# A change to a kernel

A Trainium2 kernel in raw Bass. Each change is traced through the code before it is run; then its result is given, and at the end why.

## The inputs

From the reference program:

~~~python
kernel_name = 'mk_flamingo_gated_d2_seqx_r8_9332f6'
~~~

The reference program's inputs, by name, type and shape:

~~~text
x: float32 [16, 128, 128]
ctx_512: float32 [16, 77, 64]
g_xattn: float32 [2]
g_ffn: float32 [2]
L0_xattn_Wq: float32 [128, 128]
L0_xattn_Wkv: float32 [256, 64]
L0_xattn_Wo: float32 [128, 128]
L0_ffn_gate_w: float32 [128, 8]
L0_ffn_w1: float32 [8, 128, 512]
L0_ffn_w2: float32 [8, 512, 128]
L1_xattn_Wq: float32 [128, 128]
L1_xattn_bq: float32 [128]
L1_xattn_Wk: float32 [64, 128]
L1_xattn_bk: float32 [128]
L1_xattn_Wv: float32 [64, 128]
L1_xattn_bv: float32 [128]
L1_xattn_Wo: float32 [128, 128]
L1_xattn_bo: float32 [128]
L1_ffn_Wr: float32 [8, 128]
L1_ffn_br: float32 [8]
L1_ffn_W1: float32 [8, 512, 128]
L1_ffn_b1: float32 [8, 512]
L1_ffn_W2: float32 [8, 128, 512]
L1_ffn_b2: float32 [8, 128]
L1_ffn_gamma: float32 [128]
L1_ffn_beta: float32 [128]
~~~

## The kernel

This version passes the check below. Parts that the changes do not touch are left out, as marked.

~~~python
from contextlib import ExitStack
import concourse.bass as bass
from concourse import mybir
F32 = mybir.dt.float32
I32 = mybir.dt.int32
U32 = mybir.dt.uint32
BF16 = mybir.dt.bfloat16
ALU = mybir.AluOpType
ACT = mybir.ActivationFunctionType
AX = mybir.AxisListType
P = 128
B = 16
D = 128
T = 128
KL = 77
C = 64
H = 16
HD = D // H
E = 8
F = 512
FC = F // P
EPS = 1e-5
SCALE = HD ** -0.5
# ... lines 24 to 26 left out
ROW = D + 1 + 8
NT = 39
UN = 4
G = 4
# ... lines 31 to 35 left out
W = NC * G * KC
VE = 4
ROOM = 4000
L_GROUPS = ((0, 2), (2, 5), (5, 8), (8, 11), (11, 14), (14, 16))
SPREAD = 12
L_LOADS = ((0, 2), (2, 4), (4, 8), (8, 12), (12, 16))
class Step:
    def __init__(self, c, i=None):
        self.c, self.i = c, i
    def back(self, n):
        return Step(self.c - n, self.i)
    def at(self, mult, add=0):
        v = self.c * mult + add
        return v if self.i is None else self.i * (UN * mult) + v
    def lap(self, n, mult, add=0):
        v = (self.c // n) * mult + add
        return v if self.i is None else self.i * (UN // n * mult) + v
    def slot(self, n):
        return self.c % n
class Stage:
    def __init__(self, sem, n, every=1, base=0):
        self.sem, self.n, self.every, self.base = sem, n, every, base
    def wait(self, eng, b, k=None):
        v = b.lap(self.every, self.n, self.base + (self.n if k is None else k))
        if not isinstance(v, int) or v > self.base:
            eng.wait_ge(self.sem, v)
# ... lines 62 to 67 left out
    def wait(self, eng, b):
        r = b.slot(UN)
        v = b.lap(UN, self.per, self.per + self.done[r])
        if not isinstance(v, int) or v > self.done[r]:
            eng.wait_ge(self.sems[r], v)
# ... lines 73 to 75 left out
def build(nc, a, out):
    ctx = ExitStack()
    with ctx:
        def sb(name, shape, dt=F32):
            return ctx.enter_context(nc.sbuf_tensor(name, shape, dt))
        def sem(name):
            return ctx.enter_context(nc.semaphore(name))
        x = sb("x", [P, B * D])
        xfa = sb("xfa", [P, B, ROW])
        wa1 = sb("wa1", [P, E * F])
        wa2 = sb("wa2", [P, E * F])
        wb1 = sb("wb1", [P, E * F])
        wb2 = sb("wb2", [P, E * F])
# ... lines 89 to 106 left out
        xn = [sb(f"xn{r}", [P, D]) for r in range(2)]
        xnT = sb("xnT", [P, T])
        stats = [sb(f"stats{r}", [P, 6]) for r in range(2)]
        mv = sb("mv", [P, UN, 2])
        rstd = sb("rstd", [P, 4, 2])
        mx = [sb(f"mx{r}", [P, H]) for r in range(2)]
        mxp = [sb(f"mxp{r}", [P, P], BF16) for r in range(2)]
        fstats = sb("fstats", [P, 2, 6])
        fmv = sb("fmv", [P, 2, 2])
        frs = sb("frs", [P, 2, 4])
        xfT = sb("xfT", [P, 2 * T])
        lg = sb("lg", [P, 2, E])
# ... lines 119 to 174 left out
        mhalf = sb("mhalf", [P, 4])
# ... lines 176 to 211 left out
        banks = ctx.enter_context(nc.psum_tensor("banks", [P, 8 * 512], F32))
        bank = [banks[:, 512 * i:512 * (i + 1)] for i in range(8)]
        xg_dram = nc.dram_tensor("xg_rows", [E * REGION, ROW], F32, kind="Internal").ap()
        o_dram = [nc.dram_tensor(f"o_rows{l}", [NPAIR + NT * P, D], F32, kind="Internal").ap() for l in range(2)]
        ld = {k: sem("ld_" + k) for k in
# ... lines 217 to 224 left out
        def tell(eng, name):
            eng.sem_inc(told[name], 1)
# ... lines 227 to 237 left out
        ONE = dict(cmb=2, ln1=2, xn=1, t1=1, c1=1, q=1, qe=1, sc=4, mx=2, mp=2, mt=1, mtc=1, st=4, ex=4,
                   pv=2, rc=2, wo=1, x2=1,
                   xt=1, xtc=1, id=3, wc=1, m1=1, act=FC, m2=1, oc=1)
        PAIR = dict(rs1=4, f1=4, rs2=4, f2=2, t2=1, c2=1, lg=1, f3=7, rk=1, f4=3, cu=2)
        both = {k: sem(f"s_{k}") for k in ONE | PAIR}
        per_tile = ("xt", "xtc", "id", "wc", "m1", "act", "m2", "oc")
        layers = [
            {k: Stage(both[k], n, 1, l * n * (NT if k in per_tile else 0 if k == "cmb" else B)) for k, n in ONE.items()}
# ... lines 246 to 251 stand in the diff
        l_nq, l_add = sem("l_nq"), sem("l_add")
        l_nrm, l_gam = sem("l_nrm"), sem("l_gam")
        l_store, l_bet = sem("l_store"), sem("l_bet")
        def rings(name, per, n):
# ... lines 256 to 266 left out
        def seq(b):
            return slice(b.c * D, (b.c + 1) * D)
        def live(b):
            return 0 <= b.c < B
        def steps(step, more=lambda s: None):
            for s in range(B + 2):
                step(Step(s))
# ... lines 274 to 276 left out
        def k_of(l_rows, j):
            lo, hi = l_rows.start // KL, l_rows.stop // KL
            return kz[:, lo:hi, :, j * SL:j * SL + KC], hi - lo
        def k_rows(g):
            return slice(6 * g * KL, min(6 * g + 6, B) * KL)
        def by_group(ap, o):
            return ap[:, :].rearrange("p (g r) -> p g r", g=G)[:, :, o:o + G]
# ... lines 284 to 295 stand in the diff
        def row(v):
            return v.rearrange("(o d) -> o d", o=1)
        LATE = [
            (wq[1][:, :], a["L1_xattn_Wq"]), (wo[1][:, :], a["L1_xattn_Wo"]),
# ... lines 300 to 315 left out
        def _(sp):
            def load(dst, src, key):
                sp.dma_start(dst, src).then_inc(ld[key], 16)
            load(ctx_nat[:, :, :], a["ctx_512"].rearrange("b k c -> k b c"), "ctx")
            load(wkv_nat[:, :, :], a["L0_xattn_Wkv"].rearrange("(s o) c -> o s c", s=2), "w0")
            load(w_nat[:, 0, :], a["L0_xattn_Wq"], "w0")
            load(w_nat[:, 1, :], a["L0_xattn_Wo"], "w0")
            for k in range(4):
                if k == 1:
                    load(g_in[:, 0:2], a["g_xattn"].partition_broadcast(P), "g0")
                    load(g_in[:, 2:4], a["g_ffn"].partition_broadcast(P), "g0")
                    load(gate[0][:, :], a["L0_ffn_gate_w"], "g0")
# ... lines 328 to 342 stand in the diff
                    s = Step(c)
                    S["cmb"].wait(sp, s.back(UN))
                    for k in range(2):
                        sp.dma_start(ob[s.slot(UN)][:, k, :], o_dram[0][k * NTOK + c * T:k * NTOK + (c + 1) * T, :])\
                            .then_inc(s_ob[s.slot(UN)], 16)
            def load_tiles(l):
                S = layers[l]
                hear(sp, f"rowsT{l}")
                for r in range(2):
                    sp.wait_ge(s_sc[r], SC_LAYER * (l + 1))
                sp.wait_ge(s_zero, 16 * E)
                row = sp.alloc_register(f"row{l}")
                def tile(t):
                    S["xt"].wait(sp, t.back(UN))
                    apart(sp)
                    S["id"].wait(sp, t.back(UN))
                    apart(sp)
                    sp.reg_load(row, r_row[0:1, bass.ds(t.at(1), 1)])
# ... lines 361 to 370 stand in the diff
            attention()
            hear(sp, "late")
            layers[1]["ex"].wait(sp, Step(B - 1))
            load(b2_rows.rearrange("p (e f) -> p e f", e=E)[:, :, 0:D], a["L1_ffn_b2"].partition_broadcast(P), "bias")
            load_tiles(1)
            for r in range(UN):
                sp.wait_ge(s_os[1][r], s_os[1].done[r] + 16 * len(range(r, NT, UN)))
            def pair_rows(k, lo, hi):
                return o_dram[1][k * NTOK + lo * T:k * NTOK + hi * T, :].rearrange("(b p) d -> p b d", p=P)
            for g, (lo, hi) in enumerate(L_LOADS):
                for k in range(2):
                    sp.dma_start(obx[:, k, lo:hi, :], pair_rows(k, lo, hi)).then_inc(l_row[g], 16)
            for b in range(0, B, 2):
                sp.wait_ge(l_add, b // 2 + 1)
                sp.wait_ge(l_odd, b // 2 + 1)
                sp.dma_start(out[b:b + 2].rearrange("b p d -> p b d"), res[:, b:b + 2, :]).then_inc(l_store, 16)
            sp.wait_ge(l_store, 16 * B // 2)
        @block.gpsimd
        def _(pool):
# ... lines 390 to 419 left out
            two = of_head[:, 4 * G:6 * G].rearrange("p (g j) -> p g j", g=2)
# ... lines 421 to 450 left out
            def rsqrt(stage_, b, out_, tmp, var, exp_):
                apart(pool)
                pool.tensor_scalar(tmp, var, EPS, None, ALU.add).then_inc(stage_.sem, 1)
                stage_.wait(pool, b, 1)
                pool.tensor_tensor(out_, tmp, exp_, ALU.pow).then_inc(stage_.sem, 1)
            def attention(l):
                S = layers[l]
                def scatter(b, j, ks=(0, 1)):
                    at = b.c - 1 + j
                    for k in ks:
                        pool.indirect_dma_start(
                            out=xg_dram, in_=xfa[:, at, :], in_offset=None,
                            out_offset=bass.IndirectOffsetOnAxis(ap=slots[:, at, k:k + 1], axis=0),
                        ).then_inc(s_sc[b.c // 2 % 2], 16)
                def counted(b):
                    cu = S["cu"]
                    S["rk"].wait(pool, b)
                    pool.tensor_tensor(cum[:, :], cum[:, :], mb[:, 0, :], ALU.add).then_inc(cu.sem, 1)
                    cu.wait(pool, b, 1)
                    pool.tensor_tensor(cum[:, :], cum[:, :], mb[:, 1, :], ALU.add).then_inc(cu.sem, 1)
                def placed_rows(b):
                    S["f4"].wait(pool, b)
                    S["f2"].wait(pool, b)
# ... lines 474 to 492 stand in the diff
                        pool.tensor_tensor(x[:, seq(n)], ob[n.slot(UN)][:, 0, :], x[:, seq(n)], ALU.add)\
                            .then_inc(s_first, 1)
# ... lines 495 to 508 stand in the diff
                        if live_pair(b) and s.c < B:
# ... lines 510 to 529 stand in the diff
            def scatter_tiles(l):
                S = layers[l]
                def tile(t):
                    S["oc"].wait(pool, t)
# ... lines 534 to 559 left out
            for b in range(B):
                pool.wait_ge(l_nrm, b + 1)
                pool.tensor_tensor(nrm[:, b, :], nrm[:, b, :], gam[:, :], ALU.mult).then_inc(l_gam, 1)
                if b % 2:
                    pool.wait_ge(l_gam, b + 1)
                    pool.wait_ge(l_bet, 1)
                    pool.tensor_tensor(res[:, b, :], nrm[:, b, :], x[:, b * D:(b + 1) * D], ALU.add).then_inc(l_odd, 1)
        @block.tensor
        def _(pe):
# ... lines 569 to 573 left out
            def unread(o, n):
                for _ in range(n):
                    mm(o, wide[:, 0:P], wide[:, 0:o.shape[1]])
# ... lines 577 to 591 left out
            def set_up():
# ... lines 593 to 595 left out
                pe.wait_ge(ld["w0"], 16 * 3)
# ... lines 597 to 599 left out
                pe.wait_ge(ld["ctx"], 16)
# ... lines 601 to 621 left out
            def turn(g):
                src = (wb1 if g < E else wb2)[:, g % E * F:(g % E + 1) * F]
# ... lines 624 to 628 left out
            def attention(l):
# ... lines 630 to 637 left out
                def upper_scores(b):
# ... lines 639 to 645 left out
                    S["mx"].wait(pe, b.back(1))
                    scores_for_max(b, (2, 3))
                def lower_scores(b):
                    S["ex"].wait(pe, b.back(1), 2)
                    scores_for_max(b, (0, 1))
                def scores(b):
                    S["mx"].wait(pe, b)
                    S["qe"].wait(pe, Step(min(b.c + 1, B - 1)))
# ... lines 654 to 670 left out
                def weighted(b):
                    S["ex"].wait(pe, b)
# ... lines 673 to 683 left out
                def more_values(s):
                    if late_batch(s.c) is not None:
                        pe.wait_ge(v_kept, late_batch(s.c))
                        if chosen(s):
                            S["f3"].wait(pe, chosen(s), 1)
                        if placed(s):
                            S["f4"].wait(pe, placed(s), 1)
# ... lines 691 to 697 left out
                def logits(b, o):
                    if b.c == 1:
                        pe.wait_ge(ld["g0"], 16 * 3)
                    S["c2"].wait(pe, b)
                    S["f3"].wait(pe, b.back(2), 1)
                    for j in range(2):
                        ins = mm(o[:, LOGITS + E * j:LOGITS + E * (j + 1)], xfT[:, j * P:(j + 1) * P], gate[l][:, :])
                    ins.then_inc(S["lg"].sem, 1)
# ... lines 706 to 711 left out
                def turn_rows(b, o):
                    S["f2"].wait(pe, b)
                    for j in range(2):
                        ins = tr(o[:, j * P:(j + 1) * P], xfa[:, b.c - 1 + j, 0:D], P)
                    ins.then_inc(S["t2"].sem, 1)
                def ranks(b, s):
                    S["f3"].wait(pe, b, 7)
                    S["cu"].wait(pe, b.back(2))
                    S["f4"].wait(pe, b.back(2), 1)
                    if live_pair(s.back(5)):
                        S["c2"].wait(pe, s.back(5))
                    if l == 0 and b.c == 1:
                        hear(pe, "consts")
                    r0, r1 = bank[7][:, 272:280], bank[7][:, 280:288]
                    mm(r0, tri[:, :], mb[:, 0, :], True, False)
                    mm(r0, onesb[:, :], cum[:, :], False, True)
                    mm(r1, tri[:, :], mb[:, 1, :], True, False)
                    mm(r1, onesb[:, :], mb[:, 0, :], False, False)
                    mm(r1, onesb[:, :], cum[:, :], False, True).then_inc(S["rk"].sem, 1)
                def step(s):
                    b1, b2, b3, b4, b5 = (s.back(n) for n in (1, 2, 3, 4, 5))
# ... lines 733 to 743 left out
                    if live(b3):
                        weights(b3)
                    if live(b1):
                        S["c1"].wait(pe, b1)
                        mm(bank[5][:, NC * T:NC * T + P], wq[l][:, :], xnT[:, :]).then_inc(S["q"].sem, 1)
                    if placed(s):
                        ranks(placed(s), s)
                    if s.c == B:
                        logits(THIRD, bank[7])
                    if live(b2):
# ... lines 754 to 764 stand in the diff
                        if l == 0:
                            pe.wait_ge(v_kept, min(s.c + 1, B))
# ... lines 767 to 773 stand in the diff
                            S["f3"].wait(pe, chosen(s), 1)
                        if placed(s):
                            S["f4"].wait(pe, placed(s), 1)
                        turn_rows(b4, bank[7])
                    if live(b1) and b1.c > 0:
                        upper_scores(b1)
# ... lines 780 to 787 stand in the diff
                        tr(bank[1][:, 0:E], wr_nat[:, :], E)
                        say(tr(bank[1][:, E:E + FC * E], b1_in[:, :], FC * E), "gate1")
# ... lines 790 to 800 stand in the diff
                        for b in range(8, 12):
                            vals(1, b, bank[5][:, (b - 8) * NC * G * HD:])
                    else:
                        for g in range(4, 6):
                            turn(g)
                    ranks(LAST, Step(B - 1))
                    for n, counted in enumerate((cum[:, :], mb[:, 0, :], mb[:, 1, :])):
                        ins = mm(bank[6][:, COUNT:COUNT + E], onesb[:, :], counted, n == 0, n == 2)
                    say(ins, f"count{l}")
                    if l == 0:
# ... lines 811 to 818 stand in the diff
                return step, tail
            def experts(l):
                S = layers[l]
                e_reg = [pe.alloc_register(f"expert{l}_{k}") for k in range(UN)]
# ... lines 823 to 825 left out
                def expert_of(t):
                    return pe.snap(e_reg[t.slot(UN)], min_val=0, max_val=(E - 1) * F)
                def step(s):
                    t1, t2 = s.back(1), s.back(2)
# ... lines 830 to 843 left out
                    if tile_live(t2):
                        S["oc"].wait(pe, t2.back(2))
# ... lines 846 to 848 left out
                        for c in range(FC):
                            S["act"].wait(pe, t2, c + 1)
# ... lines 851 to 855 left out
            for l in range(2):
# ... lines 857 to 860 left out
                unread(bank[2 if l == 0 else 4][:, :], 34 if l == 0 else 18)
# ... lines 862 to 866 left out
                    pe.wait_ge(w_copied, 2 * E)
                pipeline(pe, NT, 8, 2, experts(l))
                if l == 0:
# ... lines 870 to 876 stand in the diff
            unread(bank[7][:, :], 14)
            pe.wait_ge(l_spread, 2 * B)
            for b in range(B):
# ... lines 880 to 882 left out
                if b >= 7:
                    mm(o, ident[:, :], xfa[:, b, 0:D], True, False)
                pe.wait_ge(l_row[[b < hi for lo, hi in L_LOADS].index(True)], 32)
# ... lines 886 to 888 left out
        def _(act):
# ... lines 890 to 892 left out
            def masked(l, g, js, src, half=""):
                hear(act, f"k{l}_{g}{half}")
                r = k_rows(g)
                for j in js:
                    dst, n = k_of(r, j)
                    link(act.activation(dst, windows(src[:, :], n), ACT.Identity,
                                        scale=mask[:, j:j + 1], bias=zero_row[:, 0:1]))
                tell(act, f"kza{l}_{g}")
            def set_up():
# ... lines 902 to 905 left out
                act.wait_ge(ld["g0"], 16 * 3)
# ... lines 907 to 918 left out
            def turn(g):
                act.wait_ge(w_turned, g + 1)
                dst = (wa1 if g < E else wa2)[:, g % E * F:(g % E + 1) * F]
                copy(dst, bank[g % 4][:, :]).then_inc(w_copied, 1)
            def attention(l):
                S = layers[l]
                def exps(b, g, n):
                    S["st"].wait(act, b, n)
# ... lines 927 to 937 stand in the diff
                def step(s):
                    b1, b2, b3, b4 = (s.back(n) for n in (1, 2, 3, 4))
                    if l == 1 and UN <= s.c + 3 < B:
                        n = Step(s.c + 3)
                        s_ob.wait(act, n)
                        rows0 = ob[n.slot(UN)][:, 0, :]
                        act.activation(rows0, rows0, ACT.Identity, scale=w01g[:, 2 * n.c:2 * n.c + 1],
                                       bias=zero_row[:, 0:1]).then_inc(s_scaled, 1)
                    if live(s) and s.c == 1:
                        normed(s)
                    if live(b1):
                        S["q"].wait(act, b1)
                        S["st"].wait(act, b3)
                        if l == 0:
                            ins = act.activation(q_s[b1.slot(2)][:, :], bank[5][:, NC * T:NC * T + P], ACT.Copy, scale=SCALE)
                        else:
                            ins = act.activation(q_s[b1.slot(2)][:, :], bank[5][:, NC * T:NC * T + P], ACT.Identity,
                                                 scale=SCALE, bias=bqs[:, :])
# ... lines 956 to 970 stand in the diff
                        if live(s):
                            S["t1"].wait(act, s)
                        exps(b2, 0, 3)
                        exps(b2, 1, 4)
                    if live(s):
# ... lines 976 to 982 stand in the diff
                    if l == 0:
                        masked(1, 0, range(G), bank[3])
                    else:
                        for g in range(4):
                            turn(g)
                    S["t2"].wait(act, LAST)
                    copied(LAST, bank[6])
# ... lines 990 to 1003 left out
            def experts(l):
# ... lines 1005 to 1007 left out
                def step(s):
# ... lines 1009 to 1013 left out
                    if tile_live(t):
# ... lines 1015 to 1017 left out
                        if l == 0:
                            act.activation(hid[:, :], bk[:, :], func).then_inc(S["act"].sem, FC)
                        else:
                            act.reg_load(c_reg[t.slot(UN)], r_col[0:1, bass.ds(t.at(1), 1)])
                            e4 = act.snap(c_reg[t.slot(UN)], min_val=0, max_val=(E - 1) * FC)
                            for c in range(FC):
                                act.activation(hid[:, c * P:(c + 1) * P], bk[:, c * P:(c + 1) * P], func,
                                               bias=b1_cols[:, bass.ds(e4 + c, 1)]).then_inc(S["act"].sem, 1)
# ... lines 1026 to 1042 left out
            for n, (lo, hi) in enumerate(L_GROUPS):
                act.wait_ge(l_mv, hi)
                act.activation(lrs[:, 0, lo:hi], lmv[:, lo:hi, 1], ACT.Sqrt, bias=eps_col[:, 0:1]).then_inc(l_rs, 1)
                act.wait_ge(l_nq, n + 1)
                for b in range(lo, hi):
                    act.activation(nrm[:, b, :], bank[b % 8][:, 0:D], ACT.Identity, scale=lrs[:, 1, b:b + 1],
                                   bias=lrs[:, 3, b:b + 1]).then_inc(l_nrm, 1)
        @block.vector
        def _(_dve):
# ... lines 1052 to 1057 left out
            def masked(g, js, src, half=""):
                hear(dve, f"k0_{g}{half}")
                r = k_rows(g)
                for j in js:
                    dst, n = k_of(r, j)
# ... lines 1063 to 1110 left out
            def norm_stats(stage_, b, src, st_, mv_, k0):
                apart(dve)
                dve.bn_stats(st_, src).then_inc(stage_.sem, 1)
# ... lines 1114 to 1116 left out
            def attention(l):
                S = layers[l]
                def stats_of(n):
                    if l == 1:
                        cm = S["cmb"]
                        if n.c < UN:
                            s_ob.wait(dve, n)
                            dve.scalar_tensor_tensor(x[:, seq(n)], ob[n.slot(UN)][:, 0, :], w01g[:, 2 * n.c:2 * n.c + 1],
                                                     x[:, seq(n)], ALU.mult, ALU.add).then_inc(cm.sem, 1)
# ... lines 1126 to 1128 left out
                        dve.scalar_tensor_tensor(x[:, seq(n)], ob[n.slot(UN)][:, 1, :], w01g[:, 2 * n.c + 1:2 * n.c + 2],
                                                 x[:, seq(n)], ALU.mult, ALU.add).then_inc(cm.sem, 1 if n.c < UN else 2)
                        cm.wait(dve, n, 2)
                    elif n.c % 4 == 0:
                        dve.wait_ge(ld[f"x{n.c // 4}"], 16)
                    S["rs1"].wait(dve, Step((n.c | 1) - UN))
                    norm_stats(S["ln1"], n, x[:, seq(n)], stats[n.slot(2)][:, :], mv[:, n.slot(UN), :], 0)
                def maxima(b):
                    r = b.slot(2)
                    S["mp"].wait(dve, b.back(2))
                    for n, g in enumerate((2, 0)):
                        S["sc"].wait(dve, b, 2 * n + 2)
                        two = banks[:, 512 * g:512 * (g + 2)].rearrange("p (i w) -> p i w", i=2)[:, :, 0:W]
                        dve.tensor_reduce(mx[r][:, G * g:G * (g + 2)].rearrange("p (i j) -> p i j", i=2),
                                          two.rearrange("p i (j k) -> p i j k", j=G), AX.X, ALU.max)\
                            .then_inc(S["mx"].sem, 1)
                    m = mx[r][:, :].rearrange("p (i j) -> p i j", i=G)
                    hi = by_group(mxp[r], 0)
                    S["mx"].wait(dve, b)
# ... lines 1148 to 1153 left out
                def read_logits(b, o):
                    f3, raw = S["f3"], o[:, LOGITS:LOGITS + 2 * E].rearrange("p (j e) -> p j e", j=2)
                    S["lg"].wait(dve, b)
                    if l == 0:
                        dve.tensor_copy(lg[:, :, :], raw).then_inc(f3.sem, 1)
                    else:
                        dve.tensor_tensor(lg[:, :, :], raw, bc3(br[:, :], 2), ALU.add).then_inc(f3.sem, 1)
                def choose(b):
                    f3, first = S["f3"], b.c - 1
                    taken_ = xfa[:, first:first + 2, D + 1:D + 3].bitcast(U32)
                    if l == 0 and b.c == 1:
                        hear(dve, "consts")
                    f3.wait(dve, b, 1)
                    for j in range(2):
                        dve.max(top[:, first + j, :], lg[:, j, :]).then_inc(f3.sem, 1)
                    f3.wait(dve, b, 3)
                    for j in range(2):
                        dve.max_index(xfa[:, first + j, D + 1:D + 9].bitcast(U32), top[:, first + j, :], lg[:, j, :])\
                            .then_inc(f3.sem, 1)
                    f3.wait(dve, b, 5)
                    S["f4"].wait(dve, b.back(2))
                    ohv = oh[:, :, :].rearrange("p (j k) e -> p j k e", k=2)
                    dve.tensor_tensor(ohv, iota8[:, :].unsqueeze(1).unsqueeze(1).to_broadcast([P, 2, 2, E]),
                                      taken_.unsqueeze(3).to_broadcast([P, 2, 2, E]), ALU.is_equal).then_inc(f3.sem, 1)
                    f3.wait(dve, b, 6)
                    S["cu"].wait(dve, b.back(2))
                    dve.tensor_tensor(mb[:, :, :], ohv[:, :, 0, :], ohv[:, :, 1, :], ALU.add).then_inc(f3.sem, 1)
                def read_ranks(b):
                    S["rk"].wait(dve, b)
                    dve.tensor_tensor(rk[:, :, :], bank[7][:, 272:288].rearrange("p (j e) -> p j e", j=2),
                                      bc3(regoff[:, :], 2), ALU.add).then_inc(S["f4"].sem, 1)
                def place(b):
                    f4, c = S["f4"], b.c
                    f4.wait(dve, b, 1)
                    dve.tensor_tensor(pick[:, :, :].rearrange("p (j k) e -> p k j e", k=2),
                                      oh[:, :, :].rearrange("p (j k) e -> p k j e", k=2),
                                      rk[:, :, :].unsqueeze(1).to_broadcast([P, 2, 2, E]), ALU.mult)\
                        .then_inc(f4.sem, 1)
                    f4.wait(dve, b, 2)
                    with nc.allow_low_precision(reason="row numbers, exact in float32 and int32"):
                        dve.tensor_reduce(slots[:, c - 1:c + 1, :].rearrange("p j k -> p (j k)"), pick[:, :, :],
                                          AX.X, ALU.add).then_inc(f4.sem, 1)
                def divided(b, o):
# ... lines 1197 to 1202 left out
                    dve.tensor_tensor(ons[:, :], o[:, 0:T], den[:, :], ALU.mult).then_inc(rc.sem, 1)
                def residual(b):
                    S["wo"].wait(dve, b)
                    dve.scalar_tensor_tensor(x[:, seq(b)], bank[6][:, 2 * T:3 * T], tg[:, l:l + 1], x[:, seq(b)],
                                             ALU.mult, ALU.add).then_inc(S["x2"].sem, 1)
                def row_stats(b):
                    f1 = S["f1"]
                    S["x2"].wait(dve, b)
                    S["f2"].wait(dve, b.back(2))
                    S["rs2"].wait(dve, b.back(2))
                    for j in range(2):
                        dve.bn_stats(fstats[:, j, :], x[:, seq(b.back(1 - j))]).then_inc(f1.sem, 1)
                    for j in range(2):
                        f1.wait(dve, b, j + 1)
                        dve.bn_aggr(fmv[:, j, :], fstats[:, j, :]).then_inc(f1.sem, 1)
                def step(s):
                    b2, b3 = s.back(2), s.back(3)
                    if s.c == 0:
                        stats_of(s)
                        stats_of(Step(1))
                    if live(b2):
# ... lines 1224 to 1241 stand in the diff
                        if live_pair(s.back(5)):
                            S["c2"].wait(dve, s.back(5))
                        values_kept(late_batch(s.c - 1), bank[7][:, 288:])
                    if live(Step(s.c + 2)):
                        stats_of(Step(s.c + 2))
                    if live(b3):
# ... lines 1248 to 1253 stand in the diff
                        place(placed(s))
                    if chosen(s):
                        choose(chosen(s))
                def normalised(b):
                    S["rs2"].wait(dve, b, 2)
                    for j in range(2):
                        dve.tensor_scalar(xfa[:, b.c - 1 + j, 0:D], x[:, seq(b.back(1 - j))], fmv[:, j, 0:1],
# ... lines 1261 to 1274 stand in the diff
                    place(LAST)
                return step, tail
            def route(l):
                tt, ts = dve.tensor_tensor, dve.tensor_scalar
                def total(out_, in_):
                    link(dve.tensor_reduce(out_, in_, AX.X, ALU.add))
# ... lines 1281 to 1284 left out
                link(tt(cmp8[:, :, :], bc3(tE[:, :], E), lt8[:, :, :], ALU.mult))
# ... lines 1286 to 1318 left out
            def experts(l):
                S = layers[l]
                w_reg = [dve.alloc_register(f"w_expert{l}_{k}") for k in range(UN)]
                def step(s):
                    if tile_live(s):
# ... lines 1324 to 1327 left out
                        dve.tensor_copy(w1s[s.slot(2)][:, :], wa1[:, bass.ds(e, F)]).then_inc(S["wc"].sem, 1)
                    t = s.back(1)
                    if tile_live(t):
# ... lines 1331 to 1335 left out
                        dve.tensor_scalar(idf[:, 0:1], xg[r][:, D + 1:D + 2].bitcast(U32), t_e[:, one], float(NTOK),
                                          ALU.not_equal, ALU.mult).then_inc(idt.sem, 1)
                        idt.wait(dve, t, 1)
                        dve.tensor_tensor(idf[:, 1:2], idf[:, 0:1], xg[r][:, D:D + 1], ALU.add).then_inc(idt.sem, 1)
                        idt.wait(dve, t, 2)
                        dve.tensor_scalar(ids[r][:, :], idf[:, 1:2], t_valid[:, one], t_alt[:, one],
                                          ALU.mult, ALU.add).then_inc(idt.sem, 1)
                    t = s.back(2)
                    if tile_live(t):
# ... lines 1345 to 1347 left out
                        o, src = o_sb[t.slot(UN)][:, :], bank[5 + t.slot(2)][:, 0:D]
# ... lines 1349 to 1360 left out
                    if l == 0 and s.c == 8:
                        dve.wait_ge(ld["w1"], 16 * len(LATE))
# ... lines 1363 to 1368 left out
            for l in range(2):
# ... lines 1370 to 1373 left out
                S = layers[l]
                S["f4"].wait(dve, LAST)
                route(l)
                gate_gaps(l)
# ... lines 1378 to 1384 stand in the diff
                pipeline(dve, NT, 8, 2, experts(l))
                if l == 0:
                    kept_from(range(4), bank[3], B + 8)
                    kept_from(range(4, 8), bank[4], B + 12)
                else:
                    xv = x[:, :].rearrange("p (b d) -> p b d", b=B)
                    link(dve.tensor_tensor(xv, xv, bet[:, :].unsqueeze(1).to_broadcast([P, B, D]), ALU.add))
                    dve.sem_inc(l_bet, 1)
            def shift(n):
                lo, hi = L_GROUPS[n]
                dve.wait_ge(l_rs, n + 1)
                dve.reciprocal(lrs[:, 1, lo:hi], lrs[:, 0, lo:hi]).then_inc(l_rec, 1)
                dve.wait_ge(l_rec, n + 1)
                dve.scalar_tensor_tensor(lrs[:, 3, lo:hi], lmv[:, lo:hi, 0], -1.0, lrs[:, 1, lo:hi],
                                         ALU.mult, ALU.mult).then_inc(l_nq, 1)
            def add(b):
                dve.wait_ge(l_gam, b + 1)
                dve.tensor_tensor(res[:, b, :], nrm[:, b, :], x[:, b * D:(b + 1) * D], ALU.add).then_inc(l_add, 1)
# ... lines 1403 to 1442 left out
~~~

## The check

Each version is built for the chip and then run in the instruction-level simulator with its race detector on. The run must end, and the outputs must be finite and agree with the reference within bounds. A version can fail by a data race, a semaphore race, a deadlock, NaN or inf, wrong values, a read of memory that it has not written, or a refusal by the build. The simulator fills memory that was never written with NaN and refuses most reads of bytes that still belong to an earlier tile.

## Change 1, to the kernel above

~~~diff
--- before.py
+++ after.py
@@ -246,6 +246,7 @@
             | {k: Stage(both[k], n, 2, l * n * (B // 2 - (k == "cu"))) for k, n in PAIR.items()}
             for l in range(2)]
         s_scaled, s_first = sem("s_scaled"), sem("s_first")
+        s_alone = sem("s_alone")
         l_row = [sem(f"l_row{g}") for g in range(len(L_LOADS))]
         l_mix, l_spread, l_odd, l_rec = sem("l_mix"), sem("l_spread"), sem("l_odd"), sem("l_rec")
         l_sum, l_mv, l_rs = sem("l_sum"), sem("l_mv"), sem("l_rs")
@@ -284,12 +285,14 @@
         def live_pair(b):
             return b.c % 2 == 1 and live(b)
         def chosen(s):
-            if s.c >= B:
-                return THIRD if s.c == B else None
+            if s.c > B:
+                return None
+            if s.c >= B - 2:
+                return s.back(5) if live_pair(s.back(5)) else None
             return s.back(6) if live_pair(s.back(6)) else None
         def placed(s):
-            if s.c > B:
-                return THIRD
+            if s.c >= B - 1:
+                return s.back(6) if live_pair(s.back(6)) else None
             return s.back(7) if live_pair(s.back(7)) else None
         LAST, PRIOR, THIRD, FOURTH = Step(B - 1), Step(B - 3), Step(B - 5), Step(B - 7)
         LOGITS, COUNT = 2 * T, 2 * T + 2 * E
@@ -328,15 +331,24 @@
                 load(x[:, 4 * k * D:4 * (k + 1) * D].rearrange("p (b d) -> p b d", b=4),
                      a["x"][4 * k:4 * k + 4].rearrange("b p d -> p b d"), f"x{k}")
             def load_rest():
-                load(wa1[:, :].rearrange("p (e f) -> p e f", e=E), a["L0_ffn_w1"].rearrange("e d f -> d e f"), "wa1")
-                load(wa2[:, :].rearrange("p (e c d) -> p e c d", e=E, c=FC),
-                     a["L0_ffn_w2"].rearrange("e (c p) d -> p e c d", p=P), "wa2")
-                with nc.allow_non_contiguous_dma(reason="two biases of 128 numbers, reordered"):
-                    for dst, src in LATE:
-                        load(dst, src, "w1")
-                load(wb1[:, :].rearrange("p (e c d) -> p e c d", e=E, c=FC),
-                     a["L1_ffn_W1"].rearrange("e (c p) d -> p e c d", p=P), "wb1")
-                load(wb2[:, :].rearrange("p (e f) -> p e f", e=E), a["L1_ffn_W2"].rearrange("e d f -> d e f"), "wb2")
+                w1_, w2_ = a["L0_ffn_w1"], a["L0_ffn_w2"].rearrange("e (c p) d -> e p c d", p=P)
+                w3_, w4_ = a["L1_ffn_W1"].rearrange("e (c p) d -> e p c d", p=P), a["L1_ffn_W2"]
+                blocks = lambda w, e: w[:, e * F:(e + 1) * F].rearrange("p (c d) -> p c d", c=FC)
+                pieces = ([lambda e=e: load(wa1[:, e * F:(e + 1) * F], w1_[e], "wa1") for e in range(E)]
+                          + [lambda e=e: load(blocks(wa2, e), w2_[e], "wa2") for e in range(E)]
+                          + [lambda e=e: load(blocks(wb1, e), w3_[e], "wb1") for e in range(E)]
+                          + [lambda e=e: load(wb2[:, e * F:(e + 1) * F], w4_[e], "wb2") for e in range(E)])
+                def late_rows():
+                    with nc.allow_non_contiguous_dma(reason="two biases of 128 numbers, reordered"):
+                        for dst, src in LATE:
+                            load(dst, src, "w1")
+                for c in range(B):
+                    layers[0]["mx"].wait(sp, Step(c))
+                    pieces[2 * c]()
+                    layers[0]["ex"].wait(sp, Step(c))
+                    pieces[2 * c + 1]()
+                    if c == B // 2:
+                        late_rows()
             def attention():
                 S = layers[1]
                 for c in range(B):
@@ -361,10 +373,10 @@
                     r = sp.snap(row, min_val=0, max_val=E * REGION - P)
                     sp.dma_start(xg[t.slot(UN)][:, :], xg_dram[bass.ds(r, P), :]).then_inc(s_xg[l][t.slot(UN)], 16)
                 pipeline(sp, NT, UN, 0, tile)
-            load_rest()
             hear(sp, "rows")
             for e in range(E):
                 sp.dma_start(xg_dram[e * REGION:e * REGION + P, :], zero_row[:, :]).then_inc(s_zero, 16)
+            load_rest()
             load_tiles(0)
             for r in range(UN):
                 sp.wait_ge(s_os[0][r], 16 * len(range(r, NT, UN)))
@@ -474,19 +486,17 @@
                 def deviations(b):
                     S["f1"].wait(pool, b)
                     rsqrt(S["rs2"], b, frs[:, :, 1], frs[:, :, 0], fmv[:, :, 1], mhalf[:, 0:2])
+                    if b is LAST:
+                        pool.sem_inc(S["rs2"].sem, 2)
+                        return
                     S["rs2"].wait(pool, b, 2)
                     pool.tensor_tensor(frs[:, :, 2], fmv[:, :, 0], frs[:, :, 1], ALU.mult).then_inc(S["rs2"].sem, 1)
                     S["rs2"].wait(pool, b, 3)
                     pool.tensor_scalar(frs[:, :, 3], frs[:, :, 2], -1.0, None, ALU.mult).then_inc(S["rs2"].sem, 1)
                 def step(s):
                     b4, b8, b9 = (s.back(n) for n in (4, 8, 9))
-                    if live_pair(b4):
+                    if live_pair(b4) and live(s):
                         deviations(b4)
-                    if s.c == B:
-                        placed_rows(FOURTH.back(2))
-                        scatter(FOURTH.back(2), 1)
-                    if s.c == B + 1:
-                        scatter(FOURTH, 1)
                     if l == 1 and UN <= s.c + 3 < B:
                         n = Step(s.c + 3)
                         pool.wait_ge(s_scaled, n.c - UN + 1)
@@ -495,14 +505,24 @@
                     if live(s) and s.c % 2 == 0:
                         rs, of = S["rs1"], Step(s.c + 1)
                         eps_, r_, q_, nq = (rstd[:, k, :] for k in range(4))
-                        two = mv[:, s.slot(UN):s.slot(UN) + 2, :]
+                        S["xn"].wait(pool, s.back(1))
+                        if l == 1 and s.c == 0:
+                            S["ln1"].wait(pool, s)
+                            pool.tensor_scalar(eps_[:, 0:1], mv[:, 0, 1:2], EPS, None, ALU.add).then_inc(s_alone, 1)
+                            pool.wait_ge(s_alone, 1)
+                            pool.tensor_tensor(r_[:, 0:1], eps_[:, 0:1], mhalf[:, 0:1], ALU.pow).then_inc(s_alone, 1)
+                            pool.wait_ge(s_alone, 2)
+                            pool.tensor_tensor(q_[:, 0:1], mv[:, 0, 0:1], r_[:, 0:1], ALU.mult).then_inc(s_alone, 1)
+                            pool.wait_ge(s_alone, 3)
+                            pool.tensor_scalar(nq[:, 0:1], q_[:, 0:1], -1.0, None, ALU.mult).then_inc(s_alone, 1)
+                        lo = 1 if l == 1 and s.c == 0 else 0
+                        two = mv[:, s.slot(UN) + lo:s.slot(UN) + 2, :]
                         S["ln1"].wait(pool, of)
-                        S["xn"].wait(pool, s.back(1))
-                        rsqrt(rs, of, r_, eps_, two[:, :, 1], mhalf[:, 0:2])
+                        rsqrt(rs, of, r_[:, lo:2], eps_[:, lo:2], two[:, :, 1], mhalf[:, lo:2])
                         rs.wait(pool, of, 2)
-                        pool.tensor_tensor(q_, two[:, :, 0], r_, ALU.mult).then_inc(rs.sem, 1)
+                        pool.tensor_tensor(q_[:, lo:2], two[:, :, 0], r_[:, lo:2], ALU.mult).then_inc(rs.sem, 1)
                         rs.wait(pool, of, 3)
-                        pool.tensor_scalar(nq, q_, -1.0, None, ALU.mult).then_inc(rs.sem, 1)
+                        pool.tensor_scalar(nq[:, lo:2], q_[:, lo:2], -1.0, None, ALU.mult).then_inc(rs.sem, 1)
                     if placed(s):
                         counted(placed(s))
                     for b, js in ((b8, (0,)), (b9, (1,))):
@@ -510,20 +530,28 @@
                             placed_rows(b)
                             for j in js:
                                 scatter(b, j)
+                    if s.c == B - 1:
+                        scatter(FOURTH.back(2), 1)
                     if s.c == B:
                         placed_rows(FOURTH)
                         scatter(FOURTH, 0)
+                        scatter(FOURTH, 1, (0,))
+                        deviations(PRIOR)
+                        scatter(FOURTH, 1, (1,))
                     if s.c == B + 1:
                         placed_rows(THIRD)
                         scatter(THIRD, 0)
+                        scatter(THIRD, 1)
                 def tail():
-                    scatter(THIRD, 1)
+                    counted(PRIOR)
+                    placed_rows(PRIOR)
+                    scatter(PRIOR, 0, (0,))
                     deviations(LAST)
-                    counted(PRIOR)
-                    for b in (PRIOR, LAST):
-                        placed_rows(b)
-                        scatter(b, 0)
-                        scatter(b, 1)
+                    scatter(PRIOR, 0, (1,))
+                    scatter(PRIOR, 1)
+                    placed_rows(LAST)
+                    scatter(LAST, 0)
+                    scatter(LAST, 1)
                 return step, tail
             def spread_weight(n):
                 pool.tensor_scalar(spread[:, n, :], ident[:, :], w01[:, n:n + 1], None, ALU.mult).then_inc(l_spread, 1)
@@ -754,11 +782,16 @@
                         turn_max(b2)
                         scores(b2)
                         less_max(b2)
+                    if s.c == B + 1:
+                        S["f4"].wait(pe, THIRD, 1)
+                        turn_rows(PRIOR, bank[7])
                     if live(s):
                         S["xn"].wait(pe, s)
                         tr(bank[4][:, NC * T:NC * T + P], xn[s.slot(2)][:, :], P).then_inc(S["t1"].sem, 1)
                     if live(b3):
                         project(b3)
+                    if s.c == B + 1:
+                        logits(PRIOR, bank[7])
                     if live_pair(b5) and s.c < B:
                         if placed(s):
                             S["f4"].wait(pe, placed(s), 1)
@@ -767,7 +800,7 @@
                         logits(b5, bank[7])
                     if l == 0:
                         more_values(s)
-                    if live_pair(b4):
+                    if live_pair(b4) and live(s):
                         if l == 0:
                             pe.wait_ge(v_kept, min(s.c + 1, B))
                         if chosen(s):
@@ -780,8 +813,8 @@
                 def tail():
                     weighted(LAST)
                     weights(LAST)
+                    ranks(PRIOR, Step(B - 1))
                     values(LAST, bank[5])
-                    logits(PRIOR, bank[7])
                     project(LAST)
                     if l == 0:
                         pe.wait_ge(ld["w1"], 16 * len(LATE))
@@ -790,11 +823,10 @@
                         for g, o in enumerate((3, 4, 0)):
                             keys(1, g, bank[o])
                     else:
-                        pe.wait_ge(ld["wb1"], 16)
-                        pe.wait_ge(ld["wb2"], 16)
+                        pe.wait_ge(ld["wb1"], 16 * E)
+                        pe.wait_ge(ld["wb2"], 16 * E)
                         for g in range(4):
                             turn(g)
-                    ranks(PRIOR, Step(B - 1))
                     turn_rows(LAST, bank[6])
                     logits(LAST, bank[6])
                     if l == 0:
@@ -811,8 +843,8 @@
                         S["f4"].wait(pe, LAST, 1)
                         for b in range(12, B):
                             vals(1, b, bank[7][:, (b - 12) * NC * G * HD:])
-                        pe.wait_ge(ld["wa1"], 16)
-                        pe.wait_ge(ld["wa2"], 16)
+                        pe.wait_ge(ld["wa1"], 16 * E)
+                        pe.wait_ge(ld["wa2"], 16 * E)
                     else:
                         for g in range(6, 2 * E):
                             turn(g)
@@ -870,7 +902,7 @@
                     for b in range(8):
                         vals(1, b, bank[3 + b // 4][:, b % 4 * NC * G * HD:])
                     S["oc"].wait(pe, Step(NT - 1))
-                    unread(bank[0][:, :], 30)
+                    unread(bank[0][:, :], 35)
             layers[1]["oc"].wait(pe, Step(NT - 1))
             for b in range(7):
                 mm(bank[b][:, 0:D], ident[:, :], xfa[:, b, 0:D], True, False)
@@ -927,11 +959,19 @@
                     act.activation(probs[b.slot(2)][g][:, :], bank[(4, 5, 0, 1)[g]][0:M, 0:NC * T], ACT.Exp)\
                         .then_inc(S["ex"].sem, 1)
                 def normed(s):
-                    S["rs1"].wait(act, Step(s.c | 1))
+                    if l == 1 and s.c == 0:
+                        act.wait_ge(s_alone, 4)
+                    else:
+                        S["rs1"].wait(act, Step(s.c | 1))
                     S["t1"].wait(act, s.back(2))
                     r = s.slot(2)
                     act.activation(xn[r][:, :], x[:, seq(s)], ACT.Identity, scale=rstd[:, 1, r:r + 1],
                                    bias=rstd[:, 3, r:r + 1]).then_inc(S["xn"].sem, 1)
+                def normalised(b):
+                    S["rs2"].wait(act, b)
+                    for j in range(2):
+                        act.activation(xfa[:, b.c - 1 + j, 0:D], x[:, seq(b.back(1 - j))], ACT.Identity,
+                                       scale=frs[:, j, 1:2], bias=frs[:, j, 3:4]).then_inc(S["f2"].sem, 1)
                 def copied(b, o):
                     S["lg"].wait(act, b.back(2))
                     copy(xfT[:, :], o[:, 0:2 * P]).then_inc(S["c2"].sem, 1)
@@ -956,15 +996,14 @@
                         ins.then_inc(S["qe"].sem, 1)
                     if live(s) and s.c != 1:
                         normed(s)
+                    if s.c == B + 1:
+                        normalised(PRIOR)
                     if live(b2):
                         S["mt"].wait(act, b2)
                         S["st"].wait(act, b3)
                         copy(mxs[:, :], bank[3][:, W:W + T // 2].bitcast(BF16)).then_inc(S["mtc"].sem, 1)
-                        if live_pair(b4) and b4.c < B - 3:
-                            S["rs2"].wait(act, b4)
-                            for j in range(2):
-                                act.activation(xfa[:, b4.c - 1 + j, 0:D], x[:, seq(b4.back(1 - j))], ACT.Identity,
-                                               scale=frs[:, j, 1:2], bias=frs[:, j, 3:4]).then_inc(S["f2"].sem, 1)
+                        if live_pair(b4) and live(s):
+                            normalised(b4)
                         S["pv"].wait(act, b2.back(2))
                         exps(b2, 2, 1)
                         exps(b2, 3, 2)
@@ -976,7 +1015,7 @@
                         S["t1"].wait(act, s)
                         S["q"].wait(act, b1)
                         copy(xnT[:, :], bank[4][:, NC * T:NC * T + P]).then_inc(S["c1"].sem, 1)
-                    if live_pair(b4):
+                    if live_pair(b4) and live(s):
                         S["t2"].wait(act, b4)
                         copied(b4, bank[7])
                 def tail():
@@ -1224,18 +1263,19 @@
                         maxima(b2)
                     if l == 0 and s.c == 2:
                         kept_from(range(VE), bank[7], 0)
+                    if s.c > B:
+                        read_ranks(THIRD)
+                        place(THIRD)
                     if live(b3):
                         S["pv"].wait(dve, b3)
                         divided(b3, bank[6])
-                    if placed(s):
-                        if chosen(s):
-                            S["lg"].wait(dve, chosen(s))
+                    if placed(s) and s.c <= B:
                         read_ranks(placed(s))
-                        if s.c > B:
-                            place(placed(s))
-                    if s.c == B + 1:
-                        normalised(PRIOR)
-                    if chosen(s):
+                    if s.c > B:
+                        S["t2"].wait(dve, PRIOR)
+                        S["lg"].wait(dve, THIRD)
+                        dve.tensor_copy(xfT[:, :], bank[7][:, 0:2 * P]).then_inc(S["c2"].sem, 1)
+                    if chosen(s) and (chosen(s).c == s.c - 6 or s.c == B):
                         read_logits(chosen(s), bank[7])
                     if l == 0 and late_batch(s.c - 1) is not None:
                         dve.wait_ge(v_made, late_batch(s.c - 1) + 1)
@@ -1248,6 +1288,11 @@
                         if l == 0 and b3.c == 0:
                             hear(dve, "tg")
                         residual(b3)
+                    if s.c > B:
+                        read_logits(PRIOR, bank[7])
+                        choose(PRIOR)
+                    if chosen(s) and chosen(s).c == s.c - 5 and s.c < B:
+                        read_logits(chosen(s), bank[7])
                     if live_pair(b3):
                         row_stats(b3)
                     if placed(s) and s.c <= B:
@@ -1261,14 +1306,11 @@
                                           frs[:, j, 1:2], ALU.subtract, ALU.mult).then_inc(S["f2"].sem, 1)
                 def tail():
                     divided(LAST, bank[5])
-                    S["lg"].wait(dve, PRIOR)
-                    read_logits(PRIOR, bank[7])
+                    read_ranks(PRIOR)
+                    place(PRIOR)
                     residual(LAST)
                     row_stats(LAST)
-                    choose(PRIOR)
                     normalised(LAST)
-                    read_ranks(PRIOR)
-                    place(PRIOR)
                     read_logits(LAST, bank[6])
                     choose(LAST)
                     read_ranks(LAST)
@@ -1378,7 +1420,7 @@
                 if l == 0:
                     kept_from(range(8, 12), bank[5], B)
                 if l == 0:
-                    dve.wait_ge(ld["wa1"], 16)
+                    dve.wait_ge(ld["wa1"], 16 * E)
                 else:
                     dve.wait_ge(ld["bias"], 16)
                     dve.wait_ge(w_copied, E)
~~~

### Trace

1. Hunks in order.
- `s_alone` is a new semaphore.
- `chosen`/`placed` are rescheduled for the last steps.
- The weights load in 32 pieces, paced by layer 0 `mx`/`ex`; `load_rest` moves behind the zero rows.
- Pool: `deviations` is gated, moved for PRIOR and cut short for LAST. Batch 0 of layer 1 is normalised alone (`rstd`, `mv`). Scatters are reordered.
- PE: PRIOR's turn and logits move into step 17 (bank 7), `ranks(PRIOR)` moves up, weight waits become `16 * E`, and `unread` goes from 30 to 35.
- ACT: `normalised(PRIOR)` is added, and `normed(0)` waits on `s_alone`.
- DVE: `xfT` is copied from bank 7 at step 17, and reads and choices are reordered. The `wa1` wait is also `16 * E`.

2. The schedule by hand, with B = 16 and steps 0 to 17. `chosen`: 7→1, 9→3, 11→5, 13→7, 14→9, 16→11. `placed`: 8→1, 10→3, 12→5, 14→7, 15→9, 17→11. PRIOR = 13 and LAST = 15 are handled explicitly. Every odd batch is chosen and placed once.

3. Is anything missing at step 14? PE issues `logits(b5)` with b5 = 9 after `project`. DVE reads it after `residual(11)`, because `chosen(s).c == s.c - 5`. `more_values` waits for f3(9,1) only after those logits are issued. `choose(9)` needs f4(7) and cu(7). `place(7)` precedes it on DVE at step 14, and pool runs `counted(7)` at step 14. No cycle here.

4. Step 15: `ranks(9)` waits for f3(9,7), made at the end of DVE step 14. DVE reads the ranks before `values_kept`. PE waits for f4(9,1) before `turn_rows(11)`, so bank 7 is not written during that read. Step 16: `logits(THIRD)` needs c2(11), which ACT made at step 15 (b4 = 11). DVE reads them early, since `s.c == B`.

5. Step 17, bank 7.
- PE `ranks(11)` waits for f3(11,7). DVE's `read_ranks(THIRD)` gives f4(11,1).
- PE then runs `turn_rows(PRIOR)`, which also waits for f2(13).
- f2(13) comes from ACT `normalised(PRIOR)` after rs2(13), made by pool at step 16 from f1(13), which is DVE `row_stats(13)` of step 16.
- DVE waits for t2(13) and lg(11), then copies to `xfT`. The last reader of `xfT`, `logits(THIRD)`, is therefore finished.
- `logits(PRIOR)` waits for c2(13), and `read_logits(PRIOR)` waits for lg(13).
- `project(14)` needs `divided(14)`, which precedes the copy on DVE. The chain closes without a cycle.
- Could `values_kept` meet `logits(PRIOR)` in bank 7? `pe.wait_ge(v_kept, min(s.c + 1, B))` asks for all 16 at step 15, so no values batch is left for step 17. The definition of `late_batch` is left out.

6. Tail. PE `ranks(PRIOR)` needs f3(13,7) (DVE step 17), cu(11) (pool step 17) and f4(11,1). It does not need `divided(LAST)`. DVE then takes `divided(LAST)`, `read_ranks(PRIOR)`, `place(PRIOR)`. ACT `copied(LAST)` waits for lg(13), which follows DVE's write of `xfT`. This is ordered.

7. Scatters. At step 15 the b8 loop places batch 7 and sends j = 0; the new line sends j = 1. Batch 9 goes at step 16 as two, one and one. Batch 11 goes at step 17, and 13 and 15 go in the tail. Each pair still issues four, so the `SC_LAYER` totals hold.

8. Loads. Each of `wa1`, `wa2`, `wb1`, `wb2` gets 8 increments of 16 = 128, and the printed waits ask for `16 * E` = 128. `blocks` gives [P, 4, 128] against `w2_[e]` of [128, 4, 128]. LATE is issued at c = 8, before PE's tail wait on `w1`. ex(15) is produced in ACT step 17 and needs none of the late pieces. Could the SP queue block attention? The ctx, x and gate loads are issued earlier, so it does not.

9. `s_alone`. Layer 1, s = 0: pool waits for ln1(0), then four operations with waits 1, 2, 3 between them. ACT waits for 4 before reading `rstd[:, 1, 0]` and `rstd[:, 3, 0]`. The pair operations then write column 1 only (`lo` = 1) and still give four rs1 increments. Column 0 is rewritten at s = 2 after xn(1). This closes.

10. rs2 for LAST. `rsqrt` does `tensor_scalar(...).then_inc(sem, 1)`, waits k = 1, then `tensor_tensor(out_, tmp, exp_, ALU.pow).then_inc(sem, 1)`. Then comes `pool.sem_inc(S["rs2"].sem, 2)` with no wait before it. Layer 0 numbers: seven pairs leave 28, the add makes 29, the pow makes 30, and the bare increment adds 2. DVE `normalised(LAST)` waits `S["rs2"].wait(dve, b, 2)`, which is 7·4 + 2 = 30.

11. Does something order the bare increment after the pow? The Trainium skill (PSUM page, on engine and sequencer instructions) says semaphore ops run on the sequencer, which waits only for earlier instructions to be dispatched, not completed. The count can thus go 29 → 31 while the pow is in flight, and 30 is met by the wrong increment. DVE then reads `frs[:, j, 1:2]` as its scalar while pool writes `frs[:, :, 1]`. The old code waited for k = 2 on pool before its third increment, so 30 could only mean the pow. The early return skips that wait. `apart(pool)` stands before the add, so it cannot help. DVE reaches this wait straight after `row_stats(LAST)`, the same work that releases pool, so it is really waiting when the increments arrive.

12. Could another DVE wait cover it? `normalised(LAST)` follows `row_stats(LAST)` directly, and that waits only for x2, f2(13) and rs2(13). None names the pow. Layer 1 repeats it with 62.

13. Weighing. The rescheduling, loads, `s_alone` and bank 7 chains close. What remains is the ambiguous wait on rs2 in layer 0's tail, met by either the pow or the bare `sem_inc`. The stale `frs` read is its consequence, so a semaphore race is forecast ahead of the data race. The doubt is whether the simulator treats `sem_inc` as following the pow's completion.

Verdict before the run: it fails with a semaphore race (chance of passing: 42 in 100).

### Result

The version failed with a semaphore race.

~~~text
SemaphoreRace: DVE (I-12073) waits for semaphore $201 s_rs2 >= 30, which can be met by Pool (I-1521) (incremented it to 29), Pool (I-1523) (incremented it to 30) and also by Pool (I-1521) (incremented it to 29), Pool (I-1524) (incremented it to 32): on hardware the wait may pass after either.
~~~

## Trying a fix

Steps 10 and 11 found this fault. In layer 0, I-1521 is the add (29), I-1523 the pow (30) and I-1524 the bare `pool.sem_inc(S["rs2"].sem, 2)`, which can follow 29 directly. DVE's wait for 30 in `normalised(LAST)` then passes without the pow.

~~~diff
--- before.py
+++ after.py
@@ -487,8 +487,8 @@
                     S["f1"].wait(pool, b)
                     rsqrt(S["rs2"], b, frs[:, :, 1], frs[:, :, 0], fmv[:, :, 1], mhalf[:, 0:2])
+                    S["rs2"].wait(pool, b, 2)
                     if b is LAST:
                         pool.sem_inc(S["rs2"].sem, 2)
                         return
-                    S["rs2"].wait(pool, b, 2)
                     pool.tensor_tensor(frs[:, :, 2], fmv[:, :, 0], frs[:, :, 1], ALU.mult).then_inc(S["rs2"].sem, 1)
                     S["rs2"].wait(pool, b, 3)
~~~

Pool now waits for 30, or 62 in layer 1, before the bare increment, so that increment is ordered after both increments that DVE counts. Totals stay at four per pair and the two unused operations stay omitted. The wait needs only the add and pow already issued on Pool, so it closes no cycle. The remaining risk is another race in the rescheduled tail or the separate batch 0 path, which this first report may have hidden. Chance of passing: 80 in 100.

The patched version passed the check.

The pass bears out the cure: the bare increment now comes after the count of 30, so DVE's wait can be met only once the pow has completed. The patched version was not run on a chip. With a bare increment kept right after the pow, this wait gives the order; Pool no longer issues `scatter(PRIOR, 0, (1,))` while the pow is in flight. By the same rule, the pow could instead carry all three increments, with no bare one. The other hunks were not tested one by one.

## Why change 1 failed

The deciding rule comes from the Trainium skill's PSUM page: a sequencer's semaphore op waits only for the dispatch of earlier engine instructions, while an increment attached to an instruction fires at its completion. A chip could therefore take a stale deviation.

The same DVE wait stood in the original kernel. There, Pool's `S["rs2"].wait(pool, b, 2)` held back the third increment until the pow's had arrived.

The trace in hindsight. The forecast was right, decided by steps 10 and 11.

Step 12 is false in "waits only for x2, f2(13) and rs2(13)": `row_stats` also has `f1.wait(dve, b, j + 1)`. That does not order the pow either.

Step 1 is false in that PRIOR's turn moves into step 17: the old `if live_pair(b4):` already ran `turn_rows(b4, bank[7])` there for batch 13. The turn moves earlier within that step, and only the logits come from the tail.

Step 11's "it is really waiting when the increments arrive" is a timing guess that the race does not need. Step 5 rests in part on the left-out `late_batch`. Step 7 holds on printed code: the scatter loop's condition is `if live_pair(b) and s.c < B:`.

The result settles the doubt about `sem_inc`: the checker does not treat it as following the pow's completion. The patched version's pass supports the closed rescheduling, load and `s_alone` chains in simulation.

To carry over. When an early return replaces the last increments of a stage by a bare `sem_inc`, check every intermediate count still awaited: if the bare increment can reach it while the producing instruction is in flight, mend it, for example by ordering the bare one after that instruction's own increment or after the consumer's wait, or by letting the producing instruction carry the whole amount.
